# A change to a kernel

A Trainium2 kernel in raw Bass. Each change is traced through the code before it is run; then its result is given, and at the end why.

## The inputs

The reference program's inputs, by name, type and shape:

~~~text
L0_attn_x: float32 [16, 512, 128]
L0_attn_W_q: float32 [128, 128]
L0_attn_b_q: float32 [128]
L0_attn_W_k: float32 [128, 128]
L0_attn_b_k: float32 [128]
L0_attn_W_v: float32 [128, 128]
L0_attn_b_v: float32 [128]
L0_attn_W_o: float32 [128, 128]
L0_attn_b_o: float32 [128]
L0_attn_rel_k_table: float32 [5, 8]
L0_attn_rel_v_table: float32 [5, 8]
L0_ffn_router_w: float32 [8, 128]
L0_ffn_router_bias: float32 [8]
L0_ffn_sw1: float32 [128, 256]
L0_ffn_sw3: float32 [128, 256]
L0_ffn_sw2: float32 [256, 128]
L0_ffn_ew1: float32 [8, 128, 128]
L0_ffn_ew2: float32 [8, 128, 128]
~~~

## The kernel

This version passes the check below. Parts that the changes do not touch are left out, as marked.

~~~python
from contextlib import ExitStack
import numpy as np
import concourse.bass as bass
from concourse import mybir
F32 = mybir.dt.float32
F16 = mybir.dt.float16
BF16 = mybir.dt.bfloat16
U32 = mybir.dt.uint32
F32R = mybir.dt.float32r
ALU = mybir.AluOpType
ACT = mybir.ActivationFunctionType
AX = mybir.AxisListType
P = 128
NSEQ, SEQ = 16, 512
NT = SEQ // P
H, D = 16, 8
NPAIR, NGRP = H // 2, H // 4
SCALE = float(D) ** -0.5
# ... lines 19 to 21 left out
HALF = P // 2
M_ROW = HALF - 1
NE, HR, HS = 8, 128, 256
NC = HS // P
DIAG = P + 1
QT0 = 12
WIDTH = [SEQ - P * kt for kt in range(NT)]
E_UNITS = [[(0, 0, 0)], [(0, 1, 0), (0, 3, 384)], [(0, 2, 0), (1, 2, 256)], [(1, 0, 0)], [(1, 1, 0), (1, 3, 384)]]
S_UNITS = [[(0, 3, 0)], [(0, 2, 0), (0, 0, 384)], [(0, 1, 0), (1, 1, 256)], [(1, 3, 0)], [(1, 2, 0), (1, 0, 384)]]
NU = len(E_UNITS)
ROUNDS = NU * NGRP
NUNIT = 2 * ROUNDS
HALF_UNITS = NUNIT // 2
PROB_AT = {(pr, kt): (u, at) for u, parts in enumerate(E_UNITS) for pr, kt, at in parts}
AT = {"e_sums": 1, "av2": 2, "v0": 5, "m1": 5, "av3": 6, "xT": 6, "s_tok": 7, "oT": 8, "q": 9,
      "av0": 10, "oproj": 10, "k": 10, "m0": 15, "av1": 17, "xn2": 18, "logits": 19}
STAGE = {"av2": "C", "e_sums": "A", "m1": "B", "s_tok": "A", "av3": "C", "v0": "A", "oT": "C", "xT": "F",
# ... lines 39 to 49 stand in the diff
class Step:
    def __init__(self, t0, u=None):
        self.t0, self.u = t0, u
        self.F, self.A, self.B, self.C = self._on(t0).values()
        self.f, self.a, self.b, self.c = t0, t0 - 1, t0 - 2, t0 - 3
    @staticmethod
    def _on(t):
        return {stage: 0 <= t - lag < NSEQ for lag, stage in enumerate("FABC")}
    def seq(self, s0):
        return s0 if self.u is None else self.u * 2 + s0
    def at(self, count, rate):
        return count if self.u is None else self.u * (2 * rate) + count
    def _uses(self, order, what):
        before = sum(self._on(t)[STAGE[w]] for t in range(self.t0) for w in order)
        return before + sum(self._on(self.t0)[STAGE[w]] for w in order[:order.index(what)])
    def misc(self, what):
        return self.at(self._uses(MISC_ORDER, what), len(MISC_ORDER))
    def s_use(self, what):
        n = self._uses(S_RING, what)
        return self.at(n, len(S_RING)), n % RING
    def s_turn(self, what):
        return self.at(self._uses(S_RING, what) // RING, len(S_RING) // RING)
    def e_use(self, what):
        n = self._uses(E_RING, what)
        return self.at(n, len(E_RING)), n % RING
    def e_turn(self, what):
        return self.at(self._uses(E_RING, what) + 1 - RING, len(E_RING))
    def e_past(self):
        return self.at(sum(self._on(t)[STAGE[w]] for t in range(self.t0) for w in E_RING), len(E_RING))
# ... lines 79 to 117 left out
        self.st = st
# ... lines 119 to 127 left out
        self.st, self.first = Step(0, f.u), self.n
# ... lines 129 to 144 left out
def block_kernel(nc, x, W_q, b_q, W_k, b_k, W_v, b_v, W_o, b_o, rel_k, rel_v,
                 router_w, router_bias, sw1, sw3, sw2, ew1, ew2, out):
    ctx = ExitStack()
    with ctx:
        def sb(name, shape, dt=F32):
            return ctx.enter_context(nc.sbuf_tensor(name, shape, dt))
        def sem(name):
            return ctx.enter_context(nc.semaphore(name))
        ident = sb("ident", [P, P])
        ident16 = sb("ident16", [P, P], F16)
        below = sb("below", [P, P], BF16)
        below_r = sb("below_r", [P, P], BF16)
        masked_at = sb("masked_at", [P, HALF + 1], BF16)
        head_sel = sb("head_sel", [P, D, NPAIR, 2])
# ... lines 159 to 169 left out
        rk_all = sb("rk_all", [P, 3, D])
        rk_own = sb("rk_own", [P, 3, D])
        feature = sb("feature", [P, D])
# ... lines 173 to 177 left out
        rv = sb("rv", [P, 3, D])
# ... lines 179 to 186 left out
        gates_dram = nc.dram_tensor("gates_dram", [NSEQ * NE * NT, P], F32, kind="Internal").ap()
# ... lines 188 to 192 left out
        with ExitStack() as fronts:
            def sb_front(name, shape, dt=F32):
                return fronts.enter_context(nc.sbuf_tensor(name, shape, dt))
# ... lines 196 to 210 left out
        mx = sb("mx", [P, QT0 + NT, H])
# ... lines 212 to 225 left out
        num = sb("num", [P, NT, 8, D])
        o_tok = sb("o_tok", [P, NT, P])
        oT = sb("oT", [P, SEQ])
# ... lines 229 to 239 left out
        xn2T = oT
# ... lines 241 to 249 left out
        with ExitStack() as attention:
            def sb_attention(name, shape, dt=F32):
                return attention.enter_context(nc.sbuf_tensor(name, shape, dt))
# ... lines 253 to 255 left out
            prob = [sb_attention(f"prob{i}", [P, NU, 2, SEQ]) for i in range(2)]
# ... lines 257 to 261 left out
        w_low = sb("w_low", [P, 12, P])
        w_second = sb("w_second", [P, NC + NE, P])
        sb("rest_of_stacks", [P, 2, P])
        xeT = [sb(f"xeT{i}", [P, SEQ]) for i in range(2)]
        xe_high = [sb(f"xe_high{i}", [P, SEQ]) for i in range(2)]
        xe_low = [sb(f"xe_low{i}", [P, SEQ]) for i in range(2)]
        tanh_u = sb("tanh_u", [P, SEQ])
        silu2 = sb("silu2", [P, SEQ])
        hidden = [sb(f"hidden{i}", [P, SEQ]) for i in range(HIDDEN)]
        hidden_high = [sb(f"hidden_high{i}", [P, SEQ]) for i in range(HIDDEN)]
        hidden_low = [sb(f"hidden_low{i}", [P, SEQ]) for i in range(HIDDEN)]
        w2_high = sb("w2_high", [P, NC + NE, P])
        w2_low = sb("w2_low", [P, NC + NE, P])
# ... lines 275 to 288 stand in the diff
            stats2 x1_ready stats3 xn2_ready xnT_stored
            ffn_loaded ffn_const w_split xe_loaded0 xe_loaded1 xe_split
            gate_made gateT_full gateT_copied gates_stored front_full act_ready hidden_ready high_ready low_ready
            dve_low second_done fT_ready f_tok_full stats4 rs4_ready z4_ready out_ready stored""".split()
        S = {n: sem(n) for n in names}
        x_loaded = [S["x_loaded0"], S["x_loaded1"], S["x_loaded2"]]
        stacks = [[S[f"stacks{par}{half}"] for half in range(2)] for par in range(2)]
# ... lines 296 to 303 stand in the diff
        x_v = x.rearrange("b (i p) d -> p b i d", p=P)
        out_v = out.rearrange("b (i p) d -> p b i d", p=P)
        def split_heads(v):
            return v.rearrange("(hf p4 b d) -> b hf d p4", hf=2, b=2, d=D)
        passed = {n: S["passed_" + n] for n in ("sp", "pool", "dve", "pe")}
        block = ctx.enter_context(nc.Block())
        @block.sync
        def _(sp):
            def load(dst, src):
                sp.dma_start(dst, src, allow_slow_non_contiguous=True).then_inc(S["qk_loaded"], 16)
            sp.dma_start(xr[:, 0, :].rearrange("p (i d) -> p i d", i=NT), x_v[:, 0]).then_inc(x_loaded[0], 16)
            for dst, src in ((wq_in, W_q), (wk_in, W_k)):
                load(dst[:, :], src)
            load(rk_all[:, :, :], rel_k[0:3, :].partition_broadcast(P))
            for dst, src in ((bq, b_q), (bk_in, b_k)):
                for c in range(4):
                    load(dst[32 * c:32 * c + 32, :], split_heads(src)[c // 2, c % 2])
# ... lines 321 to 324 left out
            def load_gate(s, e):
                rows = gates_dram.rearrange("(s e t) p -> s e (t p)", e=NE, t=NT)[s, e]
                sp.dma_start(gate_rows[:, e, :], rows.partition_broadcast(P)).then_inc(gate_in[e], 16)
            def stacks_out(st, s, half):
                par, prs = s % 2, slice(4 * half, 4 * half + 4)
                if s < 2:
                    sp.wait_ge(S["k_rows"], s + 1)
                    sp.wait_ge(S["q_rows"], s + 1)
                for stk, parts in ((qs[par], (qh, qh, ql, ql)), (ks[par], (kh, kl, kh, kl))):
                    if s == 0 and half == 0 and stk is ks[par]:
                        continue
                    for b in range(2):
                        for r, part in enumerate(parts):
                            lo = 64 * b + D * r
                            src = 64 * b + 32 * half
                            sp.dma_start(stk[lo:lo + D, prs, :], part[src:src + 32, :]).then_inc(stacks[par][half], 16)
# ... lines 341 to 345 left out
            def maxima_out(st, s, half):
                wait_apart(sp, S["misc_free"], st.misc(f"m{half}") + 1, passed["sp"])
                for b in range(2):
                    row = HALF * b + M_ROW
                    sp.dma_start(qs[s % 2][row:row + 1, 4 * half:4 * half + 4, :],
                                 mT[half][b:H // 2:2, :]).then_inc(mrow[half], 16)
            def step(st):
                if st.A:
                    need(sp, S["e_full"], st.e_past())
# ... lines 355 to 359 left out
                if st.t0 == NSEQ + 1:
                    sp.wait_ge(S["e_full"], st.e_past())
                    for dst, src in ((w_first[:, 0:2, :], sw1.rearrange("d (c h) -> d c h", c=NC)),
# ... lines 363 to 366 left out
                        sp.dma_start(dst, src).then_inc(S["ffn_loaded"], 16)
                if st.F:
                    wait_apart(sp, S["qk_split"], st.at(2 * (st.f + 1), 2), passed["sp"])
                    if st.B:
                        wait_apart(sp, S["e_full"], st.e_use(f"e{HALF_UNITS - 1}")[0] + 1, passed["sp"])
# ... lines 372 to 377 left out
                if st.t0 == NSEQ + 2:
                    sp.wait_ge(S["gateT_copied"], 2)
                    full = EARLY // NT
                    rows = P * full
                    sp.dma_start(gates_dram[0:rows].rearrange("(g r) p -> r g p", r=P),
                                 gate_sb[:, 0:full, :]).then_inc(S["gates_stored"], 16)
                    sp.dma_start(gates_dram[rows:EARLY * NE * NT],
                                 gate_sb[0:EARLY * NE * NT - rows, full, :]).then_inc(S["gates_stored"], 16)
# ... lines 386 to 392 left out
                if st.C:
                    wait_apart(sp, S["misc_free"], st.misc("xn2") + 1, passed["sp"])
# ... lines 395 to 420 left out
        def _(pool):
# ... lines 422 to 425 left out
            zeros(pool.memset(below[:, :], 1.0))
# ... lines 427 to 430 left out
            zeros(pool.memset(e1[:, 0:1], MASKED / D))
# ... lines 432 to 438 left out
            pool.affine_select(out=below[:, :], in_=below[:, :], compare_op=ALU.is_ge, fill=0.0, base=0,
                               pattern=[[-1, P]], channel_multiplier=1).then_inc(S["const_ready"], 1)
            for half in range(2):
                v = head_sel[:, :, 4 * half:4 * half + 4, :]
                pool.affine_select(out=v, in_=v, compare_op=ALU.not_equal, fill=1.0, base=-32 * half,
                                   pattern=[[-4, D], [-1, NPAIR // 2], [-64, 2]],
# ... lines 445 to 463 left out
            def normalise(st, seq, dst, src, mv, var, rs, got):
                wait_apart(pool, S[got], st.at(seq + 1, 1), passed["pool"])
                own.mark(pool.tensor_scalar(var[:, :], mv[:, :, 1], 1.0, EPS, ALU.mult, ALU.add))
                own.mark(pool.tensor_tensor(dst, src, mv[:, :, 0:1].to_broadcast([P, NT, P]), ALU.subtract))
# ... lines 468 to 473 left out
            def mask_tiles(st, lo, hi):
                for g, part in ((i // NU, i % NU) for i in range(lo, hi)):
                    last = {0: 3, 1: 3, 2: 5, 3: 9, 4: 9}[part]
                    wait_apart(pool, S["e_done"], st.e_use(f"e{2 * NU * g + last}")[0] + 1, passed["pool"])
                    pb = prob[g % 2][:, :, :, :].rearrange("p u b c -> p (u b) c")
                    halves = prob[g % 2][:, :, :, :].rearrange("p u b (n c) -> p (u b n) c", n=2)
                    v = {0: pb[:, 0:4, 0:DIAG], 1: pb[:, 2:4, SEQ - P:SEQ], 2: halves[:, 8:12, 0:DIAG],
                         3: pb[:, 6:10, 0:DIAG], 4: pb[:, 8:10, SEQ - P:SEQ]}[part]
                    cols = [[0, 2], [1, P]] if part in (1, 4) else [[0, 4], [1, DIAG]]
                    pool.affine_select(out=v, in_=v, compare_op=ALU.is_ge, fill=0.0, base=-2,
                                       pattern=cols, channel_multiplier=-1).then_inc(S["p_masked"], 1)
            def split(st):
                wait_apart(pool, S["e_done"], st.e_use("k")[0] + 1, passed["pool"])
# ... lines 487 to 492 left out
            def near_half(st, s, half):
                pool.wait_ge(S["p_ready"], st.at(2 * s + half + 1, 2))
                if half == 0:
                    pool.wait_ge(s_free[st.s_use("v0")[1]], st.s_turn("v0") + 1)
                    pool.wait_ge(S["v_shifted"], st.at(32 * (st.a + 1), 32))
                    need(pool, S["o_ready"], st.at(2 * (s - 1), 2))
                hs = slice(half * 8, half * 8 + 8)
                cols = slice(half * 64, half * 64 + 64)
                for n in range(2):
                    a = v_near[:, n, :, cols].rearrange("p t (h d) -> p t h d", d=D)
                    o = pv_near[:, n, :, cols].rearrange("p t (h d) -> p t h d", d=D)
                    pb = p01[:, n, :, hs].unsqueeze(3).to_broadcast([P, NT, 8, D])
# ... lines 505 to 574 left out
            for part in end_parts.values():
                part(Ffn(NSEQ - 1), NSEQ - 1, 0)
        @block.scalar
        def _(act):
            def load(dst, src):
                act.dma_start(dst, src, allow_slow_non_contiguous=True).then_inc(S["attn_loaded"], 16)
# ... lines 581 to 588 left out
            def first_keys():
                act.wait_ge(S["k_rows"], 1)
                act.wait_ge(S["qk_split"], 2)
                for b in range(2):
                    for r, part in enumerate((kh, kl, kh, kl)):
                        lo = HALF * b + D * r
                        act.dma_start(ks0[lo:lo + D, 0:NPAIR // 2, :],
                                      part[HALF * b:HALF * b + 32, :]).then_inc(stacks[0][0], 16)
            def roll_halves():
                act.wait_ge(S["const_ready"], N_POOL_CONST)
                act.copy(below_r[0:HALF, :], below[HALF:P, :]).then_inc(S["rolled"], 1)
                act.copy(below_r[HALF:P, :], below[0:HALF, :]).then_inc(S["rolled"], 1)
            def exp_unit(st, i):
                g, u, b = i // (2 * NU), i % (2 * NU) // 2, i % 2
                n, bank = st.e_use(f"e{i}")
                act.wait_ge(S["e_full"], n + 1)
                if i % (2 * NU) == 0:
                    need(act, S["av_full"], st.at(NGRP * st.b + g - 1, NGRP))
                act.activation(prob[g % 2][:, u, b, :], ps_e[bank][:, :], ACT.Exp,
                               scale=SCALE).then_inc(S["e_done"], 1)
            def xT_out(st):
                n, bank = st.e_use("xT")
                act.wait_ge(S["e_full"], n + 1)
                act.copy(xnT[:, 1:1 + SEQ], ps_e[bank][:, :]).then_inc(S["e_done"], 1)
            def q_out(st):
                n, bank = st.e_use("q")
                act.wait_ge(S["e_full"], n + 1)
                if st.t0 == 0:
                    act.wait_ge(S["const_ready"], N_QK_CONST)
                if st.f > 0:
                    act.wait_ge(S["e_ready"], st.at(2 * st.f, 2))
                    act.wait_ge(S["qk_split"], st.at(2 * st.f, 2))
                    for half in range(2):
                        act.wait_ge(stacks[(st.f - 1) % 2][half], st.at(256 * ((st.f - 1) // 2 + 1), 128))
                act.activation(qh[:, :], ps_e[bank][:, :], ACT.Identity, bias=bq[:, :])
                act.activation(qf[:, :], ps_e[bank][:, :], ACT.Identity, bias=bq[:, :]).then_inc(S["e_done"], 1)
            def k_out(st):
                n, bank = st.e_use("k")
                act.wait_ge(S["e_full"], n + 1)
                act.activation(kh[:, :], ps_e[bank][:, :], ACT.Identity, bias=bk[:, :])
                act.activation(kf[:, :], ps_e[bank][:, :], ACT.Identity, bias=bk[:, :]).then_inc(S["e_done"], 1)
            def kd_out(st, i):
                if i == 0:
                    act.wait_ge(S["e_done"], st.e_use("k")[0] + 1)
                act.activation(kd[i][:, :], kf[:, :], ACT.Identity, bias=dk[:, i:i + 1]).then_inc(S["kd_ready"], 1)
            def v_out(st):
                n, bank = st.s_use("v0")
                act.wait_ge(S["s_full"], n + 1)
                need(act, S["av_full"], st.at(NGRP * (st.a - 1), NGRP))
# ... lines 638 to 644 stand in the diff
                need(act, S["xnT_stored"], st.at(16 * st.c, 16))
                act.copy(oT[:, :], ps_e[bank][:, :]).then_inc(S["e_done"], 1)
            def s_rows_out(st):
                act.wait_ge(S["misc_full"], st.misc("e_sums") + 1)
                act.activation(s_rows[:, :], ps_misc[0:64, :], ACT.Copy, scale=1.0 / M_UNIT).then_inc(S["misc_free"], 1)
            def av_out(st, s, g):
                act.wait_ge(S["av_full"], st.at(NGRP * s + g + 1, NGRP))
                act.copy(av_s[g % 2][:, :], ps_av[:, :]).then_inc(S["av_copied"], 1)
            def xn2T_out(st):
                act.wait_ge(S["misc_full"], st.misc("xn2") + 1)
                act.copy(xn2T[:, :], ps_misc[:, :]).then_inc(S["misc_free"], 1)
            def logits_out(st):
                act.wait_ge(S["misc_full"], st.misc("logits") + 1)
                act.activation(logit[:, st.seq(st.c), :], ps_misc[:, 0:NT * NE], ACT.Exp,
                               scale=-1.0).then_inc(S["misc_free"], 1)
            def mT_out(st, s, half):
                act.wait_ge(S["misc_full"], st.misc(f"m{half}") + 1)
                if s > 0:
                    act.wait_ge(mrow[half], st.at(32 * s, 32))
                act.copy(mT[half][:, :], ps_misc[:, :].bitcast(F16)[0:H // 2, 0:SEQ]).then_inc(S["misc_free"], 1)
            def p_near_exp(st, s, half):
                act.wait_ge(S["d_ready"], st.at(2 * s + half + 1, 2))
                need(act, S["near_ready"], st.at(4 * (s - 1) + 2 * half + 2, 4))
                hs = slice(half * 8, half * 8 + 8)
# ... lines 669 to 754 left out
            def ffn(f):
                if f.s0 == 0:
                    act.wait_ge(S["av_full"], NGRP * NSEQ)
                for i, (kind, k) in enumerate(UNITS):
                    if kind == "c":
# ... lines 760 to 762 left out
                        act.activation(tanh_u[:, :], c_front[0][:, :], ACT.Tanh, scale=0.5).then_inc(S["act_ready"], 1)
                    else:
                        act.wait_ge(S["front_full"], f.at(i + 1, len(UNITS)))
                        act.activation(front[k % 4][:, :], front[k % 4][:, :], ACT.Gelu).then_inc(S["act_ready"], 1)
# ... lines 767 to 776 left out
        def _(dve):
# ... lines 778 to 780 left out
            def key_buffers(i):
                dve.wait_ge(S["const_ready"], N_POOL_CONST)
                dve.tensor_copy(ks[i][:, :, :].bitcast(F32).rearrange("p n c -> p (n c)"), m_col[:, :].bitcast(
                    F32).to_broadcast([P, NPAIR * SEQ // 2])).then_inc(S["k_rows"], 1)
                dve.memset(qs[i][:, :, :].bitcast(F32), 0.0).then_inc(S["q_rows"], 1)
            def value_buffers(i):
                dve.memset(vp[i][:, :, :, :], 0.0).then_inc(S["v_rows"], 1)
                dve.wait_ge(S["v_rows"], 2 * i + 1)
                dve.memset(vp[i][:, :, :, D:D + 1], 1.0).then_inc(S["v_rows"], 1)
            def qk_constants():
                dve.wait_ge(S["qk_loaded"], 16 * N_QK_LOADS)
                for dst, src in ((wq, wq_in), (wk, wk_in)):
                    for b in range(2):
                        ready(dve.tensor_copy(
                            dst[:, 64 * b:64 * b + 64].rearrange("p (hf d p4) -> p hf d p4", hf=2, d=D),
                            src[:, :].rearrange("p (hf p4 b d) -> p b hf d p4", hf=2, b=2, d=D)[:, b]))
# ... lines 797 to 799 left out
                own.mark(dve.tensor_tensor(rk_own[:, :, :], rk_all[:, :, :],
                                           feature[:, :].unsqueeze(1).to_broadcast([P, 3, D]), ALU.mult))
# ... lines 802 to 806 left out
            def other_constants():
# ... lines 808 to 810 left out
                for i in range(2):
                    ready(dve.tensor_tensor(dv[:, i, :].rearrange("p (h d) -> p h d", d=D),
                                            rv[:, i + 1, :].unsqueeze(1).to_broadcast([P, H, D]),
                                            rv[:, 0, :].unsqueeze(1).to_broadcast([P, H, D]), ALU.subtract))
# ... lines 815 to 821 left out
            def bn(src, st_):
                for i in range(NT):
                    own.mark(dve.bn_stats(st_[:, i, :], src[:, i * P:i * P + P]))
            def aggregate(st_, mv, done):
                own.settle(passed["dve"])
                for i in range(NT):
                    last = dve.bn_aggr(mv[:, i, :], st_[:, i, :])
                    if i < NT - 1:
                        own.mark(last)
                last.then_inc(S[done], 1)
            def ln1_bn(st):
                dve.wait_ge(x_loaded[min(st.t0, 2)], 16)
                need(dve, S["xn_ready"], st.at(st.f, 1))
# ... lines 835 to 841 stand in the diff
                dve.tensor_tensor(v_back[:, :, :], v, dv[:, 0, :].unsqueeze(1).to_broadcast([P, NT, P]),
                                  ALU.add).then_inc(S["back_made"], 1)
# ... lines 844 to 860 stand in the diff
                dve.wait_ge(S["misc_full"], st.misc("s_tok") + 1)
                src = ps_misc[:, 0:NT * 64].rearrange("p (t n r) -> p n t r", t=NT, n=2)[:, :, :, 0:H]
                for n in range(2):
                    last = dve.tensor_copy(s_tok[:, n], src[:, n])
                    if n == 0:
                        own.mark(last)
                last.then_inc(S["misc_free"], 1)
                dve.wait_ge(S["misc_free"], st.misc("s_tok") + 1)
                own.settle()
                own.mark(dve.tensor_tensor(s_best[:, :, :], s_tok[:, 0], s_tok[:, 1], ALU.max))
            def max_half(st, s, half):
# ... lines 872 to 878 stand in the diff
                need(dve, S["p_ready"], st.at(2 * (s - 1) + half + 1, 2))
                dve.scalar_tensor_tensor(m16[:, :, hs], mx[:, QT0:, hs], 1.0 / M_UNIT, s_best[:, :, hs],
                                         ALU.mult, ALU.max).then_inc(S["m16_ready"], 1)
                dve.wait_ge(S["m16_ready"], st.at(2 * s + half + 1, 2))
                for k in range(2):
                    last = dve.tensor_tensor(d01[:, k, :, hs], s_tok[:, k, :, hs], m16[:, :, hs], ALU.subtract)
                    if k == 0:
                        own.mark(last)
                last.then_inc(S["d_ready"], 1)
            def av_tok_out(st, s, g):
                dve.wait_ge(S["misc_full"], st.misc(f"av{g}") + 1)
                if g == 0:
# ... lines 891 to 897 left out
                own.mark(dve.tensor_tensor(den[:, :, hs], v[:, :, :, D], p_near[par][:, :, 4 * g:4 * g + 4], ALU.add))
                cols = slice(4 * g * D, 4 * g * D + 4 * D)
                dve.tensor_tensor(num[:, :, hs, :], v[:, :, :, 0:D], near[par][:, :, cols].rearrange(
                    "p t (j d) -> p t j d", d=D), ALU.add).then_inc(S["misc_free"], 1)
                if g % 2 == 0:
                    return
                own.settle()
                own.mark(dve.reciprocal(rden[:, :, :], den[:, :, :]))
                own.settle()
                dve.wait_ge(S["misc_free"], st.misc(f"av{g}") + 1)
                both = slice(4 * (g - 1) * D, 4 * (g + 1) * D)
                dve.tensor_tensor(o_tok[:, :, both].rearrange("p t (j d) -> p t j d", d=D), num[:, :, :, :],
                                  rden[:, :, :].unsqueeze(3).to_broadcast([P, NT, 8, D]),
                                  ALU.mult).then_inc(S["o_ready"], 1)
# ... lines 912 to 918 stand in the diff
                bn(y[:, :, :].rearrange("p t c -> p (t c)"), st2)
            def x1_bn(st):
                dve.wait_ge(S["x1_ready"], st.at(st.c + 1, 1))
                bn(xr[:, st.seq(st.c), :], st3)
            own2 = Own(dve, S["dve_own2"], CHAIN_FFN)
            own2.st = Step(0)
            def do(ins):
                own2.mark(ins)
                own2.settle()
            gates = {"n": 0}
            def gate_op(ins):
                ins.then_inc(S["gate_own"], 1)
# ... lines 931 to 967 left out
                gate_do(dve.tensor_scalar(best[:, 0:n], best[:, 0:n], 1e-9, None, ALU.add))
                gate_op(dve.tensor_scalar(even[:, 0:n], normal[:, 0:n], -0.5, 0.5, ALU.mult, ALU.add))
                gate_do(dve.reciprocal(best[:, 0:n], best[:, 0:n]))
                gate_do(dve.tensor_tensor(best[:, 0:n], best[:, 0:n], normal[:, 0:n], ALU.mult))
                gate_op(dve.tensor_tensor(chosen, chosen, across(best, n), ALU.mult))
                gate_do(dve.tensor_tensor(in_two, in_two, across(even, n), ALU.mult))
                dve.tensor_tensor(gate[:, lo:hi].rearrange("p s e t -> p s t e"),
                                  in_two.rearrange("p (s t) e -> p s t e", t=NT),
                                  chosen.rearrange("p (s t) e -> p s t e", t=NT),
                                  ALU.add).then_inc(S["gate_made"], 1)
            def step(st):
                own.begin(st)
# ... lines 980 to 986 stand in the diff
                maxima(1, 2)
                if st.F:
                    ln1_bn(st)
                maxima(2, 3)
                if st.t0 == NSEQ + 1:
                    dve.wait_ge(S["misc_free"], Step(NSEQ).misc("logits") + 1)
                    gates_scores(0, EARLY)
                maxima(3, 4)
                if st.C:
                    av_tok_out(st, st.c, 2)
                maxima(4, 5)
                if st.F:
# ... lines 999 to 1045 left out
            def end_stats(f, s):
# ... lines 1047 to 1050 left out
                for i in range(NT):
                    last = dve.bn_aggr(mv2[:, i, :], st2[:, i, :])
                    if i < NT - 1:
                        own2.mark(last)
                last.then_inc(S["stats4"], 1)
            def end_scale(f, s):
                need(dve, S["out_ready"], f.at(s, 1))
                dve.wait_ge(S["rs4_ready"], f.at(s + 1, 1))
                for i in range(NT):
                    last = dve.tensor_scalar(z[:, i, :], ps_misc[:, i * P:i * P + P], mv2[:, i, 0:1], rs2[:, i:i + 1],
                                             ALU.subtract, ALU.mult)
                    if i < NT - 1:
                        own2.mark(last)
                last.then_inc(S["z4_ready"], 1)
# ... lines 1065 to 1091 left out
            def ffn(f):
# ... lines 1093 to 1095 left out
                for i, (kind, k) in enumerate(UNITS):
                    dve.wait_ge(S["act_ready"], f.at(i + 1, len(UNITS)))
                    need(dve, S["low_ready"], f.at(lows(i - HIDDEN), len(UNITS) - 1))
                    if kind == "c":
                        need(dve, S["hidden_ready"], f.at(i, len(UNITS)))
                        do(dve.scalar_tensor_tensor(silu2[:, :], tanh_u[:, :], 1.0, c_front[0][:, :], ALU.add, ALU.mult))
                        dve.scalar_tensor_tensor(hidden[hid(f, i)][:, :], silu2[:, :], 0.5, c_front[1][:, :], ALU.mult,
                                                 ALU.mult).then_inc(S["hidden_ready"], 1)
                    else:
                        dve.wait_ge(gate_in[k], f.at(16, 16))
                        dve.tensor_tensor(hidden[hid(f, i)][:, :], gate_rows[:, k, :], front[k % 4][:, :],
# ... lines 1107 to 1123 left out
            dve.wait_ge(S["misc_free"], Step(NSEQ + 2).misc("logits") + 1)
# ... lines 1125 to 1128 left out
        def _(pe):
            def s_bank(st, what):
                bank = st.s_use(what)[1]
                need(pe, s_free[bank], st.s_turn(what))
                return ps_s[bank]
            def e_bank(st, what):
                need(pe, S["e_done"], st.e_turn(what))
                return ps_e[st.e_use(what)[1]]
            def misc(st, what):
                need(pe, S["misc_free"], st.misc(what))
                return ps_misc
            def exp_unit(st, i):
                g, u, b = i // (2 * NU), i % (2 * NU) // 2, i % 2
                par, rows = st.b % 2, slice(HALF * b, HALF * b + HALF)
                scores = e_bank(st, f"e{i}")
                if i % HALF_UNITS == 0:
                    pe.wait_ge(mrow[i // HALF_UNITS], st.at(32 * (st.b + 1), 32))
                for off, kt, at in E_UNITS[u]:
                    pr = 2 * g + off
# ... lines 1148 to 1163 stand in the diff
                off, qt, at = S_UNITS[u][n]
                pe.matmul(scores[:, at:at + P * (qt + 1)], qs[par][rows, 2 * g + off, P * qt:P * qt + P],
                          ks[par][rows, 2 * g + off, 0:P * (qt + 1)], start=(n == 0), stop=False)
            def diagonals(bank, u, part):
                n = len(S_UNITS[u])
                apart = SEQ // 2 if u == 2 else P
                if part == 0 and u != 2:
                    blocks = bank[:, SEQ - 1 - n * P:SEQ - 1].rearrange("p (n c) -> p n c", n=n)
                    return blocks[:, :, 0:HALF]
# ... lines 1173 to 1188 stand in the diff
                if kt == 0:
                    need(pe, S["av_copied"], st.at(NGRP * s + g, NGRP))
                    if g == 0:
                        pe.wait_ge(S["v_ready"], st.at(s + 1, 1))
                w = WIDTH[kt]
                for j in range(4):
                    u, at = PROB_AT[j // 2, kt]
                    last = pe.matmul(ps_av[32 * j:32 * j + 32, P * kt:SEQ], vp[par][:, kt, 4 * g + j, :],
                                     prob[g % 2][:, u, j % 2, at:at + w],
                                     start=(kt == 0), stop=(kt == NT - 1))
                if kt == NT - 1:
                    last.then_inc(S["av_full"], 1)
            def transposes(dst, src, unit, done):
                for i in range(NT):
                    last = pe.transpose(dst(i), src(i), unit)
                last.then_inc(done, 1)
            def x_transpose(st):
                u = e_bank(st, "xT")
                pe.wait_ge(S["xn_ready"], st.at(st.f + 1, 1))
                transposes(lambda i: u[:, i * P:i * P + P], lambda i: xn[:, i, :], ident[:, :], S["e_full"])
            def queries(st):
                u = e_bank(st, "q")
                pe.wait_ge(S["e_done"], st.e_use("xT")[0] + 1)
                if st.t0 == 0:
                    pe.wait_ge(S["const_ready"], N_QK_CONST)
                pe.matmul(u[:, :], wq[:, :], xnT[:, 1:1 + SEQ], start=True, stop=True).then_inc(S["e_full"], 1)
            def keys(st):
# ... lines 1216 to 1222 stand in the diff
                last.then_inc(S["s_full"], 1)
            def o_transpose(st):
                u = e_bank(st, "oT")
# ... lines 1226 to 1232 stand in the diff
                last.then_inc(S["s_full"], 1)
            def e_sums(st):
                m = misc(st, "e_sums")
                pe.wait_ge(S["e_ready"], st.at(2 * (st.a + 1), 2))
                pe.matmul(m[0:32, :], head_sum[:, :], e0[:, :], start=True, stop=True)
                pe.matmul(m[32:64, :], head_sum[:, :], e1[:, :], start=True, stop=True).then_inc(S["misc_full"], 1)
            def s_tok_transpose(st):
                m = misc(st, "s_tok")
                pe.sem_inc(passed["pe"], 1)
                transposes(lambda i: m[:, i * 64:i * 64 + 64], lambda i: s_rows[:, i * P:i * P + P],
                           ident[0:64, 0:64], S["misc_full"])
            def m_transpose(st, s, half):
                m = misc(st, f"m{half}")[:, :].bitcast(F16)
                pe.wait_ge(S["m16_ready"], st.at(2 * s + half + 1, 2))
                transposes(lambda i: m[0:H // 2, i * P:i * P + P], lambda i: m16[:, i, half * 8:half * 8 + 8],
                           ident16[:, :], S["misc_full"])
            def av_transpose(st, s, g):
                m = misc(st, f"av{g}")
                pe.wait_ge(S["av_copied"], st.at(NGRP * s + g + 1, NGRP))
                transposes(lambda i: m[:, i * P:i * P + P], lambda i: av_s[g % 2][:, i * P:i * P + P],
                           ident[:, :], S["misc_full"])
            def xn2_transpose(st):
                m = misc(st, "xn2")
                pe.wait_ge(S["xn2_ready"], st.at(st.c + 1, 1))
                transposes(lambda i: m[:, i * P:i * P + P], lambda i: xn2[:, i, :], ident[:, :], S["misc_full"])
            def logits(st):
                m = misc(st, "logits")
                for i in range(NT):
                    last = pe.matmul(m[:, i * NE:i * NE + NE], xn2T[:, i * P:i * P + P], rwT[:, :],
                                     start=True, stop=True)
                last.then_inc(S["misc_full"], 1)
            def gate_transposes(early):
                dst = gate_bank if early else ps_misc
                pe.wait_ge(S["gate_made"], 1 if early else 2)
                if early:
                    pe.wait_ge(S["e_done"], Step(NSEQ + 2).e_past())
                lo, hi = (0, EARLY) if early else (EARLY, NSEQ)
                rows = gate[:, :, :, :].rearrange("p s e t -> p (s e t)")
                for i in range(lo, hi, NT):
                    n = NE * NT * min(NT, hi - i)
                    last = pe.transpose(dst[0:n, (i - lo) * NE * NT:(i - lo) * NE * NT + P],
                                        rows[:, NE * NT * i:NE * NT * i + n], ident[:, :])
                last.then_inc(S["gateT_full"], 1)
            def step(st):
                uses = {"av2": lambda: av_transpose(st, st.c, 2), "e_sums": lambda: e_sums(st),
                        "m1": lambda: m_transpose(st, st.b, 1), "s_tok": lambda: s_tok_transpose(st),
                        "av3": lambda: av_transpose(st, st.c, 3), "v0": lambda: values(st),
                        "oT": lambda: o_transpose(st), "xT": lambda: x_transpose(st), "oproj": lambda: o_proj(st),
                        "q": lambda: queries(st), "k": lambda: keys(st), "av0": lambda: av_transpose(st, st.b, 0),
                        "m0": lambda: m_transpose(st, st.a, 0), "av1": lambda: av_transpose(st, st.b, 1),
                        "xn2": lambda: xn2_transpose(st), "logits": lambda: logits(st)}
                if st.t0 == 1:
                    pe.wait_ge(S["const_ready"], N_CONST)
                    pe.wait_ge(S["rolled"], 2)
                    pe.wait_ge(S["masked_made"], 4)
                    pe.matmul(ps_av[:, 0:P], bias_v[:, :], wo[:, :], start=True, stop=True).then_inc(S["bias_full"], 1)
                if st.t0 == 2:
                    pe.wait_ge(S["bias_ready"], 1)
                here = {"F": st.F, "A": st.A, "B": st.B, "C": st.C}
                if st.t0 == NSEQ + 2:
                    gate_transposes(True)
                for r in range(ROUNDS):
                    g, u = r // NU, r % NU
# ... lines 1296 to 1314 stand in the diff
                        if g == 0 and st.C:
                            av_part(st, st.c, NGRP - 1, kt)
            pe.wait_ge(S["const_ready"], N_POOL_CONST)
            steps(pe, step)
            def first(f, i):
                kind, k = UNITS[i]
                n = len(UNITS)
                if i == 0:
                    pe.wait_ge(S["xe_split"], f.at(1, 1))
                def product(out, w):
                    for j, (ws, xs) in enumerate(((w_high, xe_high), (w_high, xe_low), (w_low, xe_high))):
                        last = pe.matmul(out, ws[:, w, :].bitcast(F32R), xs[f.s0 % 2][:, :].bitcast(F32R),
                                         start=(j == 0), stop=(j == 2))
                    return last
                if kind == "c":
                    other = UNITS.index(("c", 1 - k)) + 1
                    need(pe, S["hidden_ready"], f.at(other if k else other - n, n))
                    product(c_front[0][:, :], k)
                    product(c_front[1][:, :], NC + k).then_inc(S["front_full"], 1)
                else:
                    before = EXPERT_POS[k - 4] + 1
                    need(pe, S["hidden_ready"], f.at(before if k >= 4 else before - n, n))
                    product(front[k % 4][:, :], 2 * NC + k).then_inc(S["front_full"], 1)
            def second(f, i):
# ... lines 1339 to 1349 left out
                for j, (ws, hs) in enumerate(((w2_high, hidden_high), (w2_low, hidden_high), (w2_high, hidden_low))):
                    last = pe.matmul(ps_av[:, :], ws[:, w, :].bitcast(F32R), hs[hd][:, :].bitcast(F32R),
                                     start=(i % n == 0 and j == 0), stop=(i % n == n - 1 and j == 2))
                last.then_inc(S["second_done"], 1)
            def end_transpose(f, s):
# ... lines 1355 to 1358 left out
                for i in range(NT):
                    last = pe.transpose(ps_misc[:, i * P:i * P + P], fT[:, i * P:i * P + P], ident[:, :])
                last.then_inc(S["f_tok_full"], 1)
            def ffn(f):
                n = len(UNITS)
                if f.s0 == 0:
                    pe.wait_ge(S["w_split"], 1)
                    pe.wait_ge(S["misc_free"], Step(NSEQ + 2).misc("logits") + 1)
# ... lines 1367 to 1394 left out
~~~

## The check

Each version is built for the chip and then run in the instruction-level simulator with its race detector on. The run must end, and the outputs must be finite and agree with the reference within bounds. A version can fail by a data race, a semaphore race, a deadlock, NaN or inf, wrong values, a read of memory that it has not written, or a refusal by the build. The simulator fills memory that was never written with NaN and refuses most reads of bytes that still belong to an earlier tile.

## Change 1, to the kernel above

~~~diff
--- before.py
+++ after.py
@@ -39,11 +39,12 @@
          "oproj": "C", "q": "F", "k": "F", "av0": "B", "m0": "A", "av1": "B", "xn2": "C", "logits": "C"}
 STAGE.update({f"s{i}": "A" for i in range(NUNIT)})
 STAGE.update({f"e{i}": "B" for i in range(NUNIT)})
-def ring_order(uses, units):
-    return [what for _, what in sorted([(2 * AT[w] - 0.5, w) for w in uses] + [(i, f"{units}{i}") for i in range(NUNIT)])]
-S_RING = ring_order(("v0", "oproj"), "s")
-E_RING = ring_order(("xT", "oT", "q", "k"), "e")
-RING = 3
+def ring_order(uses, units, each):
+    return [what for _, what in sorted([(2 * AT[w] - 0.5, w) for w in uses] +
+                                       [(each * i, f"{units}{i}") for i in range(NUNIT // each)])]
+S_RING = ring_order(("v0", "oproj"), "s", 2)
+E_RING = ring_order(("xT", "oT", "q", "k"), "e", 1)
+RING = 2
 MISC_ORDER = sorted((w for w in AT if w not in S_RING + E_RING), key=AT.get)
 LOOP0, LOOP_STEPS = 3, NSEQ - 4 - (NSEQ - 4) % 2
 CHAIN_DVE, CHAIN_POOL = 33, 14
@@ -275,14 +276,14 @@
         fT = sb("fT", [P, SEQ])
         result = sb("result", [P, SEQ])
         ps_e = [ctx.enter_context(nc.psum_tensor(f"ps_e{i}", [P, SEQ], F32)) for i in range(RING)]
-        ps_s = [ctx.enter_context(nc.psum_tensor(f"ps_s{i}", [P, SEQ], F32)) for i in range(RING)]
+        ps_s = [ctx.enter_context(nc.psum_tensor(f"ps_s{i}", [P, 2, SEQ], F32)) for i in range(RING)]
         ps_av = ctx.enter_context(nc.psum_tensor("ps_av", [P, SEQ], F32))
         ps_misc = ctx.enter_context(nc.psum_tensor("ps_misc", [P, SEQ], F32))
         names = """
             attn_loaded qk_loaded x_loaded0 x_loaded1 x_loaded2 const_made const_ready rolled bias_full bias_ready
             m_made masked_made v_rows k_rows q_rows
             dve_own pool_own gate_own dve_own2 pool_own2 passed_sp passed_pool passed_dve passed_pe
-            s_full s_free0 s_free1 s_free2 e_full e_done misc_full misc_free
+            s_full s_free0 s_free1 e_full e_done misc_full misc_free
             stats1 xn_ready qk_split kd_ready e_ready stacks00 stacks01 stacks10 stacks11
             v_ready back_made v_shifted near_ready m16_ready mrow0 mrow1 d_ready p_ready
             p_masked av_full av_copied o_ready
@@ -296,8 +297,8 @@
         mrow = [S["mrow0"], S["mrow1"]]
         s_free = [S[f"s_free{i}"] for i in range(RING)]
         gate_in = [sem(f"gate_in{i}") for i in range(NE)]
-        front = [ps_e[0], ps_e[1], ps_e[2], ps_s[0]]
-        c_front = [ps_s[1], ps_s[2]]
+        front = [ps_e[0], ps_e[1], ps_s[1][:, 1], ps_s[0][:, 0]]
+        c_front = [ps_s[0][:, 1], ps_s[1][:, 0]]
         gate_bank = ps_e[(Step(NSEQ + 2).e_use("oT")[1] + 1) % RING]
         N_QK_LOADS, N_ATTN_LOADS = 2 + 1 + 8, 2 + 1 + 5
         N_CONST_MADE, N_POOL_CONST, N_QK_CONST, N_CONST = 11, 6, 6 + 6, 6 + 10
@@ -638,7 +639,7 @@
                 if st.u is None and st.a < 2:
                     act.wait_ge(S["v_rows"], 2 * st.a + 2)
                 act.copy(vp[st.a % 2][:, :, :, 0:D].rearrange("p t h d -> p (t h) d"),
-                         ps_s[bank][:, :].rearrange("p (c d) -> p c d", d=D)).then_inc(S["v_ready"], 1)
+                         ps_s[bank][:, 0].rearrange("p (c d) -> p c d", d=D)).then_inc(S["v_ready"], 1)
             def oT_out(st):
                 n, bank = st.e_use("oT")
                 act.wait_ge(S["e_full"], n + 1)
@@ -835,7 +836,7 @@
                 bn(xr[:, st.seq(st.f), :], st1)
             def values_out(st):
                 n, bank = st.s_use("v0")
-                v = ps_s[bank][:, :].rearrange("p (t c) -> p t c", t=NT)
+                v = ps_s[bank][:, 0].rearrange("p (t c) -> p t c", t=NT)
                 dve.wait_ge(S["s_full"], n + 1)
                 dve.wait_ge(S["v_ready"], st.at(st.a + 1, 1))
                 need(dve, S["v_shifted"], st.at(32 * st.a, 32))
@@ -844,17 +845,19 @@
                 need(dve, S["near_ready"], st.at(4 * st.a, 4))
                 dve.tensor_tensor(v_near[:, 0], v, dv[:, 1, :].unsqueeze(1).to_broadcast([P, NT, P]),
                                   ALU.add).then_inc(s_free[bank], 1)
-            def s_max(st, i):
-                g, u, b = i // (2 * NU), i % (2 * NU) // 2, 1 - i % 2
-                n, bank = st.s_use(f"s{i}")
-                scores, (off, qt, _) = ps_s[bank][:, :], S_UNITS[u][0]
-                h = 2 * (2 * g + off) + b
+            def s_max(st, r):
+                g, u = r // NU, r % NU
+                n, bank = st.s_use(f"s{r}")
+                scores, (off, qt, _) = ps_s[bank][:, :, :], S_UNITS[u][0]
+                h = 2 * (2 * g + off)
                 if len(S_UNITS[u]) == 1:
-                    out, src = mx[:, QT0 + qt, h:h + 1], scores
+                    out, src = mx[:, QT0 + qt, h:h + 2], scores
                 elif u == 2:
-                    out, src = mx[:, QT0 + qt, h:h + 3:2], scores.rearrange("p (n c) -> p n c", n=2)
+                    out = mx[:, QT0 + qt, h:h + 4].rearrange("p (n b) -> p b n", b=2)
+                    src = scores.rearrange("p b (n c) -> p b n c", n=2)
                 else:
-                    out, src = mx[:, 0:QT0 + 1:4, h], scores.rearrange("p (n c) -> p n c", n=NT)
+                    out = mx[:, 0:QT0 + 1:4, h:h + 2].rearrange("p r b -> p b r")
+                    src = scores.rearrange("p b (n c) -> p b n c", n=NT)
                 dve.wait_ge(S["s_full"], n + 1)
                 dve.tensor_reduce(out, src, AX.X, ALU.max).then_inc(s_free[bank], 1)
             def s_tok_out(st):
@@ -872,7 +875,7 @@
                 hs = slice(half * 8, half * 8 + 8)
                 then = st if half == 0 else Step(st.t0 - 1, st.u)
                 for i in range(RING):
-                    what = f"s{HALF_UNITS * (half + 1) - 1 - i}"
+                    what = f"s{ROUNDS // 2 * (half + 1) - 1 - i}"
                     dve.wait_ge(s_free[then.s_use(what)[1]], then.s_turn(what) + 1)
                 own.mark(dve.tensor_reduce(mx[:, QT0 + 2, hs], mx[:, 0:QT0:4, hs].rearrange("p r h -> p h r"), AX.X, ALU.max))
                 own.settle()
@@ -912,7 +915,7 @@
             def y_out(st):
                 n, bank = st.s_use("oproj")
                 dve.wait_ge(S["s_full"], n + 1)
-                dve.tensor_tensor(y[:, :, :], ps_s[bank][:, :].rearrange("p (t c) -> p t c", t=NT),
+                dve.tensor_tensor(y[:, :, :], ps_s[bank][:, 0].rearrange("p (t c) -> p t c", t=NT),
                                   bo[:, :].unsqueeze(1).to_broadcast([P, NT, P]), ALU.add).then_inc(s_free[bank], 1)
             def y_bn(st):
                 dve.wait_ge(s_free[st.s_use("oproj")[1]], st.s_turn("oproj") + 1)
@@ -980,7 +983,8 @@
                 def maxima(lo, hi):
                     if st.A:
                         for i in range(lo, hi):
-                            s_max(st, i)
+                            if i % 2:
+                                s_max(st, i // 2)
                 maxima(0, 1)
                 if st.B:
                     max_half(st, st.b, 1)
@@ -1148,16 +1152,17 @@
                     last = pe.matmul(scores[:, at:at + WIDTH[kt]], ks[par][rows, pr, P * kt:P * kt + P],
                                      qs[par][rows, pr, P * kt:SEQ], start=True, stop=True)
                 last.then_inc(S["e_full"], 1)
-            def s_unit(st, i):
+            def s_unit(st, i, pair):
                 par = st.a % 2
                 if i % HALF_UNITS == 0:
                     pe.wait_ge(stacks[par][i // HALF_UNITS], st.at(256 * (st.a // 2 + 1), 128))
                 if i == 0 and st.a < 2:
-                    pe.wait_ge(S["k_rows"], st.a + 1)
+                    pe.wait_ge(S["k_rows"], 2 * st.a + 2)
                     pe.wait_ge(S["q_rows"], st.a + 1)
-                scores = s_bank(st, f"s{i}")
-                s_part(st, i, scores, 0)
-                return scores
+                if i % 2 == 0:
+                    pair = s_bank(st, f"s{i // 2}")
+                s_part(st, i, pair[:, 1 - i % 2], 0)
+                return pair
             def s_part(st, i, scores, n):
                 g, u, b = i // (2 * NU), i % (2 * NU) // 2, 1 - i % 2
                 par, rows = st.a % 2, slice(HALF * b, HALF * b + M_ROW)
@@ -1173,16 +1178,15 @@
                 blocks = bank[:, SEQ - n * apart:SEQ].rearrange("p (n c) -> p n c", n=n)
                 at = apart - HALF - 1 if part else apart - P - 1
                 return blocks[:, :, at:at + HALF + part]
-            def s_masks(u, both):
+            def s_masks(u, pair):
                 n = len(S_UNITS[u])
                 for part in range(2):
                     for b in (1, 0):
                         rows = slice(HALF * b, HALF * b + HALF)
                         columns = masked_at[rows, 0:HALF + part].unsqueeze(1).to_broadcast([HALF, n, HALF + part])
-                        last = pe.matmul(diagonals(both[b], u, part), (below if b == part else below_r)[rows, :],
+                        last = pe.matmul(diagonals(pair[:, b], u, part), (below if b == part else below_r)[rows, :],
                                          columns, start=False, stop=(part == 1))
-                        if part == 1:
-                            last.then_inc(S["s_full"], 1)
+                last.then_inc(S["s_full"], 1)
             def av_part(st, s, g, kt):
                 par = s % 2
                 pe.wait_ge(S["p_masked"], st.at(NU * NGRP * s + NU * (g + 1), NU * NGRP))
@@ -1216,7 +1220,7 @@
                 u = e_bank(st, "k")
                 pe.matmul(u[:, :], wk[:, :], xnT[:, 1:1 + SEQ], start=True, stop=True).then_inc(S["e_full"], 1)
             def values(st):
-                u = s_bank(st, "v0")
+                u = s_bank(st, "v0")[:, 0]
                 for i in range(NT):
                     last = pe.matmul(u[:, i * P:i * P + P], xnT[:, 1 + i * P:1 + i * P + P], wv[:, :],
                                      start=True, stop=True)
@@ -1226,7 +1230,7 @@
                 pe.wait_ge(S["o_ready"], st.at(2 * (st.c + 1), 2))
                 transposes(lambda i: u[:, i * P:i * P + P], lambda i: o_tok[:, i, :], ident[:, :], S["e_full"])
             def o_proj(st):
-                u = s_bank(st, "oproj")
+                u = s_bank(st, "oproj")[:, 0]
                 pe.wait_ge(S["e_done"], st.e_use("oT")[0] + 1)
                 for i in range(NT):
                     last = pe.matmul(u[:, i * P:i * P + P], oT[:, i * P:i * P + P], wo[:, :], start=True, stop=True)
@@ -1296,19 +1300,18 @@
                     for what, use in uses.items():
                         if AT[what] == r and here[STAGE[what]]:
                             use()
-                    both = [None, None]
                     if st.B:
                         exp_unit(st, 2 * r)
                     if st.A:
-                        both[1] = s_unit(st, 2 * r)
+                        pair = s_unit(st, 2 * r, None)
                     if st.B:
                         exp_unit(st, 2 * r + 1)
                     if st.A:
-                        both[0] = s_unit(st, 2 * r + 1)
+                        pair = s_unit(st, 2 * r + 1, pair)
                         for n in range(1, len(S_UNITS[u])):
                             for i in range(2):
-                                s_part(st, 2 * r + i, both[1 - i], n)
-                        s_masks(u, both)
+                                s_part(st, 2 * r + i, pair[:, 1 - i], n)
+                        s_masks(u, pair)
                     for kt in {1: (0,), 2: (1, 2,), 3: (3,)}.get(u, ()):
                         if g > 0 and st.B:
                             av_part(st, st.b, g - 1, kt)
~~~

### Trace

1. Hunks in order.
   - Ring constants: `S_RING` gets one entry per pair of S units, `E_RING` stays per unit, and `RING` goes 3 to 2.
   - PSUM: `ps_s[i]` becomes `[P, 2, SEQ]`, `ps_e` drops to two tensors, and `s_free2` is gone.
   - `front`, `c_front`: FFN banks are re-mapped.
   - ACT `v_out`, DVE `values_out`, DVE `y_out`: they read `ps_s[bank][:, 0]`.
   - `s_max(st, r)`: one reduce per round over two banks, one `s_free` increment.
   - `max_half`: it waits on `s9`, `s8` or `s19`, `s18`.
   - DVE `maxima`: `s_max` runs on odd i only.
   - PE `s_unit`: it takes a bank pair at even i, and its `k_rows` wait goes from `st.a + 1` to `2 * st.a + 2`.
   - `s_masks`: a single `s_full` increment per round.
   - `values`, `o_proj`: they write half 0 of the pair.
   - PE `step`: `pair` replaces `both`.

2. PSUM space. `ps_e` takes 2 banks, `ps_s` 2 x 2 = 4, `ps_av` 1 and `ps_misc` 1. The sum is 8 banks of 2 KiB, exactly what a partition has. Each matmul writes `pair[:, b]`, at most 512 fp32 inside one bank.

3. Ring counts. NU = 5, ROUNDS = 20, NUNIT = 40. `S_RING` has 2 + 20 = 22 entries, 11 turns per bank per step, so `len(S_RING) // RING` is exact. Two steps make 44 uses, an even number, so the bank parity would repeat across a loop trip of two steps. `E_RING` has 44 entries, 88 in two steps, also even. The old ring of 3 gives 88 mod 3 = 1 for E; the loop driver is left out, so whether that mattered is not visible, and the question does not arise with 2.

4. Does ring order match PE issue order? Key of `v0` is 9.5, between `s4` (8) and `s5` (10); PE issues `v0` at r = 5 before its S units. `oproj` at 19.5 precedes `s10` (20), and PE issues it at r = 10 before them. `xT` at 11.5 lies between e11 and e12, and r = 6 issues it before e12. `q` at 17.5 precedes e18 at r = 9. Orders agree.

5. Is one `s_full` enough for two banks? The last mask matmul is part 1, b = 0. Everything before it on PE was issued earlier, and the Trainium skill's TensorE page states that MATMULs complete in program order. The increment is attached to that last matmul, so both banks are complete when `n + 1` is reached. Per pair there is one `s_full` and one `s_free` increment; `v0` and `oproj` also give one each. The counts balance.

6. Shapes in `s_max`. With one part, out is `[P, 2]` and src `[P, 2, 512]` reduced on X. At u = 2, out is `[P, b, n]` = 2 x 2 and src 2 x 2 x 256; pair offset 1 advances h by 2, and `(n b)` with b = 2 splits h..h+3 correctly. At u = 1, 3, 4, rows come from `NT` = 4 blocks, where `0:QT0+1:4` gives rows 0, 4, 8, 12 and two heads. For u = 1, h = 2(2g); bank index b is head h + b, matching `rows` HALF*b. Unit 2r has b = 1 and writes `pair[:, 1 - 0]`, which is bank 1. Consistent. The operand is PSUM read by VectorE into SBUF, which is allowed.

7. Accumulation flags. Each bank's first `s_part` has `start=(n == 0)`, and later parts and masks have start False. The two open groups lie in different banks, so neither clears the other's bits. The later call `s_part(st, 2 * r + i, pair[:, 1 - i], n)` uses b = 1 - i, the same bank.

8. `max_half`. For half 0 the last two score uses before it are `s9` and `s8`. `oproj` comes after `s9`, so they occupy the two different banks and cover all earlier DVE reductions. Half 1 takes `s19`, `s18` of the previous step. At that call `maxima(0, 1)` now issues nothing, which only removes work. The wait values `s_turn + 1` are reached by DVE's own earlier issues.

9. The `k_rows` wait. Who increments it? `key_buffers(i)` ends its `ks[i]` copy with `.then_inc(S["k_rows"], 1)` and its `qs[i]` memset with `.then_inc(S["q_rows"], 1)`: one each per buffer. The two per buffer belong to `v_rows`, where `value_buffers(i)` increments twice and `v_out` waits for `2 * st.a + 2`. The new value for `k_rows` has that form, but its producer was not changed.

10. Run it. At t0 = 1, a = 0: PE waits `k_rows >= 2`, needing both `key_buffers(0)` and `key_buffers(1)`. Where the second is called is left out, so this one may or may not pass. At t0 = 2, a = 1: PE waits `k_rows >= 4`. Buffers i = 0 and 1 supply 1 + 1 = 2.

11. Could a left-out line supply two more? SP waits `S["k_rows"], s + 1` for s = 0 and 1 before filling the stacks, and ACT waits `k_rows` >= 1 in `first_keys`. These unchanged waits, like the old PE wait `st.a + 1`, fit one increment per buffer: with two per buffer, `k_rows >= 2` at s = 1 would be met by buffer 0 alone. No hunk adds an increment. The total remains 2.

12. Consequence. PE blocks in `s_unit` i = 0 of step 2, so `s_full` for `s0` of that step never comes. DVE stalls in `s_max`, ACT stalls on later `e_full`, and SP and Pool follow. Nothing downstream of PE can raise `k_rows`.

13. Remaining places. `front` and `c_front` cover ps_e 0 and 1 and the four `ps_s` halves, six distinct banks. `gate_bank` is the `ps_e` not used by the last `oT`, and PE waits `e_past()` before writing it. No fault found there.

14. Weighing. The pair layout, counts and flags hold. The wait `2 * st.a + 2` on `k_rows` asks for 4 where 2 increments exist, on every schedule. No earlier race or build refusal shows in the printed lines, so the expected result is a hang of PE at its second attention sequence, if not already at the first.

Verdict before the run: it deadlocks (chance of passing: 4 in 100).

### Result

The version deadlocked.

~~~text
DeadlockException: Deadlock detected!
simulate(): machine quiescent with 18 timeline(s) still parked — deadlock:
  core 0 I-1313: parked on SemWait { wait: SyncWait { sync_type: semaphore, id: 128, ant_name: Some("e_done"), wait_mode: sem_ge_imm, wait_value: Some(10), wait_reg: None }, receive_overhead_ns: 8 }
  core 0 I-145: parked on SemWait { wait: SyncWait { sync_type: semaphore, id: 130, ant_name: Some("misc_free"), wait_mode: sem_ge_imm, wait_value: Some(5), wait_reg: None }, receive_overhead_ns: 0 }
  core 0 I-3307: parked on SemWait { wait: SyncWait { sync_type: semaphore, id: 129, ant_name: Some("misc_full"), wait_mode: sem_ge_imm, wait_value: Some(4), wait_reg: None }, receive_overhead_ns: 8 }
  core 0 I-5866: parked on SemWait { wait: SyncWait { sync_type: semaphore, id: 124, ant_name: Some("s_full"), wait_mode: sem_ge_imm, wait_value: Some(22), wait_reg: None }, receive_overhead_ns: 7 }
[cut]
~~~

## Trying a fix

Steps 9 to 12 found it: `k_rows` reaches 2, while `s_unit` asks for 4. DVE's `s_full` >= 22 is `s0` at t0 = 2, so step 1 passed; Pool's `e_done` >= 10 is `e3`. The cut message shows no `k_rows` wait. One increment per key buffer suffices.

~~~diff
--- before.py
+++ after.py
@@ -1158,5 +1158,5 @@
                     pe.wait_ge(stacks[par][i // HALF_UNITS], st.at(256 * (st.a // 2 + 1), 128))
                 if i == 0 and st.a < 2:
-                    pe.wait_ge(S["k_rows"], 2 * st.a + 2)
+                    pe.wait_ge(S["k_rows"], st.a + 1)
                     pe.wait_ge(S["q_rows"], st.a + 1)
                 if i % 2 == 0:
~~~

PE now waits for `k_rows` 1 and then 2, which the two calls of `key_buffers` supply, matching SP's waits. The pair layout, its counts and the eight PSUM banks stay as they are. The run has not yet passed step 2, so a hidden fault could lie in the shorter `ps_e` ring or in the FFN banks: `gate_bank` is now `front[0]`, and the copy out of it is left out. The printed waits make a pass likely. Chance of passing: 88 in 100.

The patched version passed the check.

The pass confirms that one `k_rows` increment per buffer is enough for PE, and that no second fault in the shorter rings, the mask counts or the FFN banks shows in the simulator; the patched version was not run on a chip. The patch cures the fault and gives up nothing of the pair layout. The forecast's "the two calls of `key_buffers`" rests on left-out lines, since only the definition is printed.

## Why change 1 failed

A wait may not ask for more than its producers can ever add. Before the change `st.a + 1` kept to that rule: 1 and then 2, one per filled buffer. The kernel would hang on a chip too: the Trainium skill's page on debugging hangs names unsatisfiable semaphore waits as a cause of hangs.

The trace in hindsight. The verdict was right, and by the real cause; steps 9 to 11 decided it.

Step 12 says "ACT stalls on later `e_full`". The printed part of the message shows no `e_full` wait; one of its parks is `misc_full` 4, which fits `s_rows_out` in step 2: three misc uses came before its `e_sums`. That is likely where ACT stopped.

Step 6 is wrong about u = 3. `S_UNITS[3]` is `[(1, 3, 0)]`, a single part, so `s_max` takes its `len(S_UNITS[u]) == 1` branch there. Only u = 1 and u = 4 use the `NT` = 4 blocks. The slip does not touch the verdict.

Step 10 left a = 0 open because the call of the second `key_buffers` is left out; the run shows that this wait was met. Step 11 inferred from unchanged waits that no unseen line adds increments, and the result bears this out.

The patched version passes with only that line changed, so the rings, shapes and masks of steps 3 to 8 and 13 hold in the simulator.

To carry over. When a change alters a semaphore wait value, recount the increments at that semaphore's own producer. A formula such as `2 * st.a + 2` may fit `v_rows` but not `k_rows`.
